# A change to a kernel

A Trainium2 kernel in raw Bass. Each change is traced through the code before it is run; then its result is given, and at the end why.

## The inputs

From the reference program:

~~~python
kernel_name = 'mk_gnn_ffn_d1_gnn_r8_61dbb5'
~~~

The reference program's inputs, by name, type and shape:

~~~text
x: float32 [1250, 512]
src: int32 [41250]
dst: int32 [41250]
L0_gnn_W1: float32 [128, 512]
L0_gnn_b1: float32 [128]
L0_gnn_W2: float32 [64, 128]
L0_gnn_b2: float32 [64]
L0_gnn_Wd1: float32 [128, 64]
L0_gnn_bd1: float32 [128]
L0_gnn_Wd2: float32 [256, 128]
L0_gnn_bd2: float32 [256]
L0_gnn_Wd3: float32 [512, 256]
L0_gnn_bd3: float32 [512]
L0_ffn_expert_weights: float32 [512, 2]
L0_ffn_expert_indices: int32 [512, 2]
L0_ffn_w1: float32 [8, 512, 256]
L0_ffn_w2: float32 [8, 256, 512]
~~~

## The kernel

This version passes the check below. Parts that the changes do not touch are left out, as marked.

~~~python
from contextlib import ExitStack
import concourse.bass as bass
from concourse import mybir
ALU = mybir.AluOpType
ACT = mybir.ActivationFunctionType
AX = mybir.AxisListType
F32 = mybir.dt.float32
BF16 = mybir.dt.bfloat16
FP16 = mybir.dt.float16
F32R = mybir.dt.float32r
I32 = mybir.dt.int32
P = 128
# ... lines 13 to 15 left out
def gnn_moe(nc, x, src, dst, W1T, b1, W2T, b2, Wd1T, bd1, Wd2T, bd2, Wd3T, bd3, gate_w, gate_i,
# ... lines 17 to 24 left out
    CH = ceil_div(N, P)
    TAIL = N - (CH - 1) * P
    NP = CH * P
    TC = T // P
# ... lines 29 to 42 left out
    NPW = NP + 24
# ... lines 44 to 49 left out
    NWIN = ceil_div(NP, SLOW)
# ... lines 51 to 56 left out
    assert CH * WIDE_LAST <= 512 and T % P == 0 and ROWS <= P and N + WIDE_LAST <= NPW and NWIN * SLOW == NP and STEP * CH <= 256
# ... lines 58 to 66 left out
    FINAL = [NBATCH - 1 - (NP - WIDE_LAST - P * (c + 1)) // ADVANCE for c in range(CH - 1)]
    COUNTED = [b + BUILD_BANKS - 1 for b in FINAL[0:EARLY]]
    assert FULL_BATCHES % BUILD_BANKS == 0 and JUDGED < PROJECTED[2] < COUNTED[0] and COUNTED[-1] < FULL_BATCHES
    SPANS = [(a, min(512, NP - a)) for a in range(0, NP, 512)]
    CHUNKS = [(a // P, (a + n) // P) for a, n in SPANS]
    assert len(SPANS) == 3 and SPANS[0][1] == T
    ctx = ExitStack()
    with ctx:
# ... lines 75 to 83 left out
        bank = [ctx.enter_context(nc.psum_tensor(f"bank{i}", [P, 512], F32)) for i in range(8)]
# ... lines 85 to 101 left out
        at2, at2_r = sb2("at2", [P, CH, NP], BF16, "at2_r")
        at_flat = at[:, :, :].rearrange("p c n -> p (c n)").bitcast(F32)
        at2_flat = at2[:, :, :].rearrange("p c n -> p (c n)").bitcast(F32)
# ... lines 105 to 107 left out
        hi_row = at2_flat[0:ROWS, 2 * rowlen:3 * rowlen].bitcast(I32)
        lo_row = at2_flat[0:ROWS, 3 * rowlen:3 * rowlen + rowlen // 2].bitcast(BF16)
        key_row = at2_flat[0:ROWS, 3 * rowlen + rowlen // 2:4 * rowlen].bitcast(BF16)
        carry_row = at2_flat[0:ROWS, 4 * rowlen:4 * rowlen + P // 2].bitcast(BF16)
        falls = at2_flat[0:ROWS, 5 * rowlen:6 * rowlen]
        frow = at2_flat[0:ROWS, 6 * rowlen:8 * rowlen].rearrange("p (k e) -> p k e", k=2)
        y1t = at2_flat[:, 0:NP]
        y2t = at2_flat[:, NP:3 * NP].rearrange("p (k n) -> p k n", k=2)
        W_HI = 3
        w1_len, w2_len = KD * FF, KF * D
        w_hi = at_r[:, 0:W_HI * (w1_len + w2_len)].rearrange("p (b n) -> p b n", b=W_HI)
        w_hi_more = at2_r[:, 4 * D:4 * D + w1_len + w2_len]
        hidden = at2_r[:, 0:4 * KF * T].rearrange("p (b h k t) -> p b h k t", b=2, h=2, k=KF)
        w1_lo = ew1_r[:, :].rearrange("p (e k n) -> p e k n", e=NE, k=KD)
        w2_lo = ew2_r[:, :].rearrange("p (e k n) -> p e k n", e=NE, k=KF)
        RING_LEN = max(RING * BATCH * (P + COLS), 5 * NP + J * SLOTS)
        ring, ring_r = sb2("ring", [P, RING_LEN], BF16, "ring_r")
        n_src = RING * BATCH * P
        hot_src = ring[:, 0:n_src].rearrange("p (r t n) -> p r t n", r=RING, t=BATCH)
# ... lines 127 to 134 stand in the diff
        xn2t_lo = ring_r[:, 0:KD * T].rearrange("p (k t) -> p k t", k=KD)
        h_raw = ring_flat[:, KD * T:KD * T + H_RAW * T].rearrange("p (b t) -> p b t", b=H_RAW)
        TP = NBATCH * BATCH
        lo2 = sb("lo2", [P, TP, 2], FP16)
        key2 = sb("key2", [P, TP, 2], FP16)
        hot_carry = sb("hot_carry", [P, FULL_BATCHES, CH], BF16)
        next_first = sb("next_first", [ROWS, 1], I32)
        first_f = sb("first_f", [ROWS, ROWG + 1])
        last_f = sb("last_f", [ROWS, ROWG + 1])
        firsts = sb("firsts", [1, NBATCH * BG])
        column_i = sb("column_i", [1, NBATCH], I32)
        lowest = sb("lowest", [1, NBATCH])
        shift = sb("shift", [1, NBATCH * BG])
        PACKED_BITS = 6
        PACKED = 1 << PACKED_BITS
        WORDS = 1
        kept_shift = sb("kept_shift", [1, NBATCH * BG])
        high_pair = sb("high_pair", [1, NBATCH])
        carry2 = sb("carry2", [P, FULL_BATCHES, 2], FP16)
        shift_i = sb("shift_i", [1, NBATCH * WORDS], I32)
        NV = 3 * ROWG + 2
        viol = sb("viol", [ROWS, NV])
        NZ = FULL_BATCHES + 3
        first_viol = sb("first_viol", [1, NZ + NV])
        n_viol = sb("n_viol", [1, 1])
        slow_i = sb("slow_i", [1, 1], I32)
        base_t = sb("base_t", [P, 1])
        xnt, xnt_r = sb2("xnt", [P, KD, NP], F32, "xnt_r")
        xnt_flat = xnt[:, :, :].rearrange("p k n -> p (k n)")
        h1t = xnt_flat[:, 0:NP]
        zt = xnt_flat[:, NP:2 * NP]
# ... lines 166 to 171 stand in the diff
        XG = 3
        xg = ring_flat[:, 0:XG * 2 * D].rearrange("p (b h n) -> p b h n", b=XG, h=2)
        hs_raw = ring_flat[:, XG * 2 * D:XG * 2 * D + KF * SLOTS].rearrange("p (k t) -> p k t", k=KF)
        hs_part = ring_flat[:, XG * 2 * D + KF * SLOTS:XG * 2 * D + 2 * KF * SLOTS].rearrange("p (k t) -> p k t", k=KF)
        hs = at2_r[:, 4 * NP:4 * NP + 4 * KF * SLOTS].rearrange("p (b h k t) -> p b h k t", b=2, h=2, k=KF)
        x2_more = at2_flat[:, 3 * NP:3 * NP + 2 * D].rearrange("p (b n) -> p b n", b=2)
        KEPT = 3
        y_out = [at2_flat[:, o:o + 2 * D].rearrange("p (h n) -> p h n", h=2) for o in (0, 2 * D, 8 * D)]
        rank_hot = ring[:, 5 * NP:5 * NP + J * SLOTS].rearrange("p (j n) -> p j n", j=J)
        skey = xn[:, :, :].rearrange("p a n -> p (a n)")[:, 0:3 * TP].rearrange("p (k t) -> p k t", k=3)
        hi_win = ring_flat[:, BATCH * P // 2:BATCH * P // 2 + TP]
        iota_slots = sb("iota_slots", [P, SLOTS], FP16)
        iota_dst = sb("iota_dst", [P, COLS], FP16)
        iota_chunk = sb("iota_chunk", [P, CH], FP16)
        before = sb("before", [P, P], BF16)
        VALUES = 5
        value = sb("value", [P, J, VALUES], BF16)
        chosen_value = sb("chosen_value", [P, J, VALUES, NE], BF16)
        repeats = sb("repeats", [P, TC])
# ... lines 191 to 281 left out
        s_hsb = sem("s_hsb")
# ... lines 283 to 303 left out
        s_p1 = sem("s_p1")
        s_p2 = sem("s_p2")
        s_agg1 = sem("s_agg1")
        s_agg1s = sem("s_agg1s")
# ... lines 308 to 312 left out
        s_q1 = sem("s_q1")
        s_q2 = sem("s_q2")
        s_q2_pad = sem("s_q2_pad")
        s_agg2 = sem("s_agg2")
# ... lines 317 to 382 left out
        def by_tile(of, a, b):
            return of[:, a * ROWT:b * ROWT].rearrange("p (r t) k -> p t r k", t=ROWT)
        def by_row(of, a, b):
            return of[:, 0:TILES].rearrange("p (t r) -> p t r", t=ROWT)[:, :, a:b].unsqueeze(3).to_broadcast(
# ... lines 387 to 406 left out
        def own_blocks(of, width):
            step = width + P
            flat = of[:, :, :].rearrange("p c n -> p (c n)")
# ... lines 410 to 419 left out
        def _(sp):
# ... lines 421 to 457 left out
            with sp.If(dense != 0):
# ... lines 459 to 465 left out
            with sp.If(sparse != 0):
                for i, rows in enumerate((xn, x2_more)):
# ... lines 468 to 476 left out
        def _(pool):
# ... lines 478 to 489 left out
            nc.gpsimd.iota(lowest[:, :], pattern=[[ADVANCE, NBATCH]], base=NP - WIDE_LAST - ADVANCE * (NBATCH - 1),
# ... lines 491 to 514 left out
            pool.wait_ge(s_shift, 1)
            nc.gpsimd.tensor_scalar(first_viol[:, 0:FULL_BATCHES], shift[:, BG - 1:FULL_BATCHES * BG:BG],
                                    float(WIDE - WINDOW), None, ALU.is_gt).then_inc(s_first_viol, 1)
            nc.gpsimd.tensor_scalar(first_viol[:, FULL_BATCHES:FULL_BATCHES + 1], shift[:, GROUPS - 1:GROUPS],
                                    float(WIDE - WINDOW), None, ALU.is_gt).then_inc(s_first_viol, 1)
            nc.gpsimd.tensor_scalar(first_viol[:, FULL_BATCHES + 1:FULL_BATCHES + 2], firsts[:, 0:1],
                                    0.0, None, ALU.is_gt).then_inc(s_first_viol, 1)
            nc.gpsimd.tensor_scalar(first_viol[:, FULL_BATCHES + 2:FULL_BATCHES + 3],
                                    firsts[:, FULL_BATCHES * BG:FULL_BATCHES * BG + 1],
                                    float(NP - WIDE_LAST), None, ALU.is_lt).then_inc(s_first_viol, 1)
            nc.gpsimd.iota(expert_no[:, :], pattern=[[1, NE]], base=0, channel_multiplier=0,
                           allow_small_or_imprecise_dtypes=True).then_inc(s_const, 1)
            nc.gpsimd.iota(value[:, :, 0], pattern=[[0, J]], base=1, channel_multiplier=1,
                           allow_small_or_imprecise_dtypes=True).then_inc(s_const, 1)
            nc.gpsimd.iota(value[:, :, 1].rearrange("p (c k) -> p c k", k=TOPK), pattern=[[P, TC], [0, TOPK]], base=0,
                           channel_multiplier=0, allow_small_or_imprecise_dtypes=True).then_inc(s_const, 1)
            nc.gpsimd.iota(slot_no[:, :, :].rearrange("p i (a b) -> p i a b", b=2), pattern=[[P, 2], [0, NE // 2], [SLOTS, 2]],
                           base=0, channel_multiplier=1, allow_small_or_imprecise_dtypes=True).then_inc(s_const, 1)
            nc.gpsimd.memset(slot[:, 1], 0.0).then_inc(s_const, 1)
            nc.gpsimd.memset(chosen2[:, J], 0.0).then_inc(s_const, 1)
# ... lines 535 to 541 stand in the diff
            pool.wait_ge(s_agg2, len(SPANS))
            for e in range(2):
                for w, hi in zip(weights(e), weights_hi(e)):
                    nc.gpsimd.tensor_copy(hi, w).then_inc(s_whi, 1)
            with pool.If(sparse != 0):
                def gather(e):
                    if e >= XG:
                        pool.wait_ge(s_xgT, 2 * (e - XG + 1))
                    nc.gpsimd.indirect_dma_start(xg[:, e % XG, 0], None, x2_rows,
                                                 bass.IndirectOffsetOnAxis(from_i[:, 0, e:e + 1].bitcast(mybir.dt.uint32), 0)
                                                 ).then_inc(s_gathered[e % XG], 16)
                    nc.gpsimd.indirect_dma_start(xg[0:MORE, e % XG, 1], None, x2_rows,
                                                 bass.IndirectOffsetOnAxis(from_i[0:MORE, 1, e:e + 1].bitcast(mybir.dt.uint32), 0)
                                                 ).then_inc(s_gathered[e % XG], 16)
                def add_to_tokens(e):
                    for i, n, ready, earlier in ((0, P, s_y, e - 2), (1, MORE, s_y_more, e - 1)):
                        if earlier >= 0:
                            pool.wait_ge(s_added[earlier % 2], 32 * (earlier // 2 + 1))
                        pool.wait_ge(ready, e + 1)
                        nc.gpsimd.indirect_dma_start(out,
                                                     bass.IndirectOffsetOnAxis(to_i[0:n, i, e:e + 1].bitcast(mybir.dt.uint32), 0),
                                                     y_out[e % KEPT][0:n, i], None, compute_op=ALU.add
# ... lines 564 to 574 left out
            with pool.If(dense != 0):
# ... lines 576 to 581 left out
        def _(dve):
# ... lines 583 to 600 left out
            v.scalar_tensor_tensor(lo_row, hi_row, -float(P // STEP), i_src, ALU.mult, ALU.add).then_inc(s_lo_row, 1)
            dve.wait_ge(s_first_f, 1)
            for g in range(ROWG):
                v.scalar_tensor_tensor(key_row[:, g * glen:(g + 1) * glen], i_dst[:, g * glen:(g + 1) * glen], first_f[:, g:g + 1],
                                       hi_row[:, g * glen:(g + 1) * glen], ALU.subtract, ALU.add).then_inc(s_key_row, 1)
            def keep_keys(a, b):
                return v.tensor_copy(by_tile(key2, a, b), by_row(bank[3], a, b))
            def one_hots(slot, lo, key, tiles=BATCH):
                for hot, of, n, lanes in ((hot_src, lo, P, iota_slots), (hot_dst, key, COLS, iota_dst)):
                    last = v.tensor_tensor(hot[:, slot, 0:tiles].rearrange("p t (n a) -> p t n a", a=2),
                                           lanes[:, 0:n].rearrange("p (n a) -> p n a", a=2).unsqueeze(1)
                                           .to_broadcast([P, tiles, n // 2, 2]),
                                           of.unsqueeze(2).to_broadcast([P, tiles, n // 2, 2]),
# ... lines 614 to 617 left out
            v.scalar_tensor_tensor(carry_row, i_dst[:, rowlen - P:], first_f[:, ROWG:], hi_row[:, rowlen - P:],
                                   ALU.subtract, ALU.add).then_inc(s_carry_row, 1)
# ... lines 620 to 630 left out
            link(v.scalar_tensor_tensor(high_pair[:, :], kept[3], float(PACKED), kept[2], ALU.mult, ALU.add))
            v.scalar_tensor_tensor(shift_i[:, :], high_pair[:, :], float(PACKED), kept[1], ALU.mult, ALU.add).then_inc(s_first, 1)
# ... lines 633 to 637 left out
            for b in range(NBATCH):
# ... lines 639 to 661 left out
                if b == CENTRED:
                    dve.wait_ge(s_colsum, 1)
                    v.scalar_tensor_tensor(w1c[:, :, 0:HID], bank[7][:, 0:HID].unsqueeze(1).to_broadcast([P, KD, HID]),
                                           -1.0 / D, w1t_sb[:, :, :], ALU.mult, ALU.add).then_inc(s_w1c, 1)
            slow = is_slow(dve)
            with dve.If(slow != 0):
# ... lines 668 to 672 left out
                v.memset(skey[:, 0, TILES:TP], -float(2 * NP)).then_inc(s_gen_begin, 1)
                v.memset(hi_win[:, TILES:TP], 0.0).then_inc(s_gen_begin, 1)
                dve.wait_ge(s_gen_rowT, 1)
                for to, of in ((skey[:, 0], bank[0]), (hi_win, bank[1])):
                    v.tensor_copy(to[:, 0:TILES].rearrange("p (r t) -> p t r", t=ROWT),
                                  of[:, 0:TILES].rearrange("p (t r) -> p t r", t=ROWT)).then_inc(s_gen_begin, 1)
                dve.wait_ge(s_gen_begin, 5)
                steps = 7
                with dve.Fori(0, NWIN) as w:
# ... lines 682 to 689 left out
                    again(v.scalar_tensor_tensor(skey[:, 1], skey[:, 1], 1.0, hi_win, ALU.add, ALU.add))
                    again(v.tensor_tensor(skey[:, 1], skey[:, 1], skey[:, 2], ALU.mult))
                    again(v.tensor_scalar(key2[:, :, :], skey[:, 1].unsqueeze(2).to_broadcast([P, TP, 2]), -1.0, None, ALU.add))
                    v.tensor_scalar(base_t[:, :], base_t[:, :], float(SLOW), None, ALU.add).then_inc(s_gen_dve, 1)
                    with dve.Fori(0, NBATCH) as b:
                        dve.wait_ge(s_gen_dve, w * steps + steps)
                        dve.wait_ge(s_gen_used, w * NBATCH + b + 1)
                        one_hots(0, lo2[:, bass.ds(b * BATCH, BATCH)], key2[:, bass.ds(b * BATCH, BATCH)]).then_inc(s_gen_ready, 1)
                    dve.wait_ge(s_gen_at, w + 1)
                    v.tensor_tensor(at2[:, :, bass.ds(w * SLOW, SLOW)],
                                    bank[0][:, 0:COLS].rearrange("p (c n) -> p c n", c=CH)[:, :, 0:SLOW],
                                    at[:, :, bass.ds(w * SLOW, SLOW)], ALU.subtract).then_inc(s_gen_at2, 1)
                dve.wait_ge(s_gen_at2, NWIN)
                dve.wait_ge(s_deg, 1)
                kept = ring[:, 0:NP].rearrange("p (c n) -> p c n", c=CH)
                swaps = list(zip(own_blocks(at, NPW), own_blocks(at2, NP), (kept[:, 0:CH - 1], kept[:, CH - 1:])))
# ... lines 706 to 715 left out
            def add_own(blocks):
                n = blocks.shape[1]
                return v.tensor_tensor(blocks, blocks, ident_bf[:, :].unsqueeze(1).to_broadcast([P, n, P]), ALU.add)
            dve.wait_ge(s_hsb, CH)
# ... lines 720 to 723 left out
            def degree_roots(a, b, of):
                link(v.tensor_scalar(deg_std[:, 0, a:b], of[:, a:b], 1.0, None, ALU.add))
                v.scalar_tensor_tensor(deg_std[:, 1, a:b], var[:, a:b], EPS, deg_std[:, 0, a:b], ALU.add,
# ... lines 727 to 740 left out
            for i, (a, b) in enumerate(HALVES):
                for c in range(a, b):
                    dve.wait_ge(s_p0, c + 1)
                    last = v.scalar_tensor_tensor(rest[:, c], h_sb[:, c, 0:HID], norm_col[:, c:c + 1], part[:, 0, c],
                                                  ALU.mult, ALU.subtract)
                last.then_inc(s_r0, 1)
            for i, (a, b) in enumerate(HALVES):
                dve.wait_ge(s_p1, i + 1)
                v.tensor_tensor(part[:, 2, a:b], rest[:, a:b], part[:, 1, a:b], ALU.subtract).then_inc(s_p2, 1)
# ... lines 750 to 754 left out
            for k in range(TOPK):
                last = v.scalar_tensor_tensor(late[:, :, k], gif[:, :, 1 - k], 1.0, gif[:, :, k], ALU.add, ALU.is_equal)
# ... lines 757 to 765 left out
            v.tensor_tensor(weight[:, :, 0], weight[:, :, 0], gw_sb[:, :, 0], ALU.add)
# ... lines 767 to 787 left out
            v.tensor_tensor(loads[:, 0], loads[:, 0], loads[:, 1], ALU.add)
            route(v.tensor_reduce(rank2[:, :, :], ranks[:, :, :, :], AX.X, ALU.add))
            v.tensor_reduce(load[:, 1:2], loads[:, 0], AX.X, ALU.max)
            route(v.scalar_tensor_tensor(rank[:, :], late_j, float(SLOTS - 1), rank2[:, :, 0], ALU.mult, ALU.add))
# ... lines 792 to 799 left out
            def scale_sum1(i):
                a, n = SPANS[i]
                dve.wait_ge(s_dinv_row, i + 1)
                dve.wait_ge(s_agg1, i + 1)
                v.tensor_tensor(h1t[:, a:a + n], bank[4 + i][:, 0:n], dinv_row[:, a:a + n], ALU.mult).then_inc(s_agg1s, 1)
            def scale_h2(i):
                a, b = CHUNKS[i]
                dve.wait_ge(s_h2, i + 1)
                v.tensor_tensor(g2[:, a:b], bank[H2_BANK[i]][:, 0:(b - a) * LAT].rearrange("p (c n) -> p c n", n=LAT),
                                dinv_col[:, a:b].unsqueeze(2).to_broadcast([P, b - a, LAT]), ALU.mult).then_inc(s_g2, 1)
            def rest_h2(i):
                a, b = CHUNKS[i]
                dve.wait_ge(s_g2, i + 1)
                dve.wait_ge(s_q0, i + 1)
                v.tensor_tensor(rest2[:, a:b], g2[:, a:b], part2[:, a:b, 0:LAT], ALU.subtract).then_inc(s_q0r, 1)
            def third_h2(i):
                a, b = CHUNKS[i]
                dve.wait_ge(s_q0r, i + 1)
                dve.wait_ge(s_q1, i + 1)
                v.tensor_tensor(part3[:, a:b, 0:LAT], rest2[:, a:b], part2[:, a:b, LAT:2 * LAT], ALU.subtract).then_inc(s_q2, 1)
            def add_bias(a, b):
# ... lines 821 to 838 stand in the diff
            v.tensor_copy(slot[0:MORE, 1].rearrange("p v e -> p (v e)"),
                          bank[0][0:MORE, VALUES * NE:2 * VALUES * NE]).then_inc(s_slots, 1)
            dve.wait_ge(s_slots, 2)
            v.tensor_tensor(slot_weight[:, :, :], slot[:, :, 2], slot[:, :, 3], ALU.add).then_inc(s_slots, 1)
            v.tensor_scalar(slot_free[:, :, :], slot[:, :, 0], 0.0, None, ALU.is_equal).then_inc(s_slots, 1)
            v.tensor_tensor(slot_token[:, :, :], slot[:, :, 0], slot[:, :, 1], ALU.add).then_inc(s_slots, 1)
            dve.wait_ge(s_slots, 5)
            v.tensor_tensor(slot_weight[:, :, :], slot_weight[:, :, :], slot[:, :, 4], ALU.add).then_inc(s_slot_weight, 1)
            v.scalar_tensor_tensor(slot_token[:, :, :], slot_free[:, :, :], float(T + 1), slot_token[:, :, :],
                                   ALU.mult, ALU.add).then_inc(s_slots, 1)
            v.tensor_tensor(slot_free[:, :, :], slot_free[:, :, :],
                            slot_no[:, :, :], ALU.mult).then_inc(s_slots, 1)
            dve.wait_ge(s_slots, 7)
            v.tensor_scalar(from_i[:, :, :], slot_token[:, :, :], -1.0, None, ALU.add).then_inc(s_from_i, 1)
# ... lines 853 to 862 stand in the diff
            def second_parts(e, slots=W_HI, only=None):
                for i, (w, hi, lo) in enumerate(zip(weights(e), weights_hi(e, slots), weights_lo(e))):
                    if only is not None and i != only:
                        continue
                    v.tensor_tensor(lo, w, hi.bitcast(F32), ALU.subtract).then_inc(s_wlo, 1)
            def hidden_rest(i):
                e, k = divmod(i, KF)
                dve.wait_ge(s_hhi, i + 1)
                v.tensor_tensor(hidden[:, e % 2, 1, k], h_raw[:, i % H_RAW], hidden[:, e % 2, 0, k].bitcast(F32),
                                ALU.subtract).then_inc(s_hlo, 1)
            def tokens_rest(c):
                dve.wait_ge(s_xn2t, c + 1)
                v.tensor_tensor(xn2t_lo[:, :, c * P:(c + 1) * P], bank[2 + c % 2][:, :].rearrange("p (k n) -> p k n", k=KD),
                                xn2t[:, :, c * P:(c + 1) * P].bitcast(F32), ALU.subtract).then_inc(s_xn2l, 1)
            def sum_rows(c):
                dve.wait_ge(s_xb, c + 1)
                dve.wait_ge(s_d3, c + 1)
                v.tensor_tensor(x_sb[:, c], x_sb[:, c], bank[4 + c % 4][:, 0:D], ALU.add).then_inc(s_x2, 1)
            for c in range(CH - 1):
# ... lines 882 to 894 left out
                if c == TC - 1:
                    dve.wait_ge(s_rstd2, 2)
                    for t in range(2, TC):
                        v.tensor_scalar(normal(t), x_sb[:, t], rstd[:, 0, t:t + 1], rstd[:, 1, t:t + 1], ALU.mult,
                                        ALU.add).then_inc(s_xn2_more, 1)
# ... lines 900 to 903 left out
            with dve.If(sparse != 0):
# ... lines 905 to 910 left out
                def sum_hidden(e):
# ... lines 912 to 914 left out
                    for m in range(KF):
                        dve.wait_ge(s_hs_part, KF * e + m + 1)
                        v.tensor_tensor(hs_raw[:, m], bank[2 + m][:, 0:SLOTS], hs_part[:, m],
                                        ALU.add).then_inc(s_hs_sum, 1)
# ... lines 919 to 943 left out
            with dve.If(dense != 0):
# ... lines 945 to 951 left out
                v.tensor_tensor(gate[:, :, :], gate_part[:, 0], gate_part[:, 1], ALU.add).then_inc(s_gate, 1)
# ... lines 953 to 957 left out
                for e in range(NE):
                    if e + 2 < NE:
                        weights_rest(e + 2)
                    for c in range(TC):
# ... lines 962 to 965 left out
                        v.scalar_tensor_tensor(x_sb[:, c], bank[4 + i % 4][:, 0:D], gate[:, c, e:e + 1], x_sb[:, c],
                                               ALU.mult, ALU.add).then_inc(s_acc, 1)
# ... lines 968 to 970 left out
        def _(act):
# ... lines 972 to 1002 left out
            def keep_h(c):
                act.wait_ge(s_h, c + 1)
                nc.scalar.copy(h_sb[:, c], bank[6][:, 0:HID + 1]).then_inc(s_hsb, 1)
            def columns(b, n, wide=WIDE):
                return nc.values_load_multi_w_load_instructions(
                    column_i[0:1, bass.ds(b, n)], engines=[act.engine], min_val=0, max_val=NPW - wide,
                    skip_runtime_bounds_check_because="columns are kept in the matrix when they are made")[1]
            def place(b, j, column, wide=WIDE):
# ... lines 1011 to 1013 left out
                nc.scalar.copy(at[:, :, bass.ds(column, wide)],
                               bank[j][:, 0:CH * wide].rearrange("p (c n) -> p c n", c=CH)).then_inc(s_placed, 1)
            act.wait_ge(s_column, 1)
            for b in range(FULL_BATCHES):
                if b % BUILD_BANKS == 0:
                    column = columns(b, BUILD_BANKS)
                if b == FULL_BATCHES - 1:
                    last_column = columns(FULL_BATCHES, 1, WIDE_LAST)[0]
                    slow = is_slow(act)
# ... lines 1023 to 1034 left out
            with act.If(slow != 0):
                with act.Fori(0, NWIN) as w:
                    act.wait_ge(s_gen_sum, w + 1)
                    nc.scalar.copy(at[:, :, bass.ds(w * SLOW, SLOW)],
# ... lines 1039 to 1044 left out
            act.wait_ge(s_hsb, CH)
            for c in range(CH):
                if c == SECOND_ROOTS:
                    take_roots(1, EARLY, CH)
                if c == EARLY:
                    act.wait_ge(s_dinv, 2)
                nc.scalar.activation(part[:, 0, c], h_sb[:, c, 0:HID], ACT.Copy, scale=norm_col[:, c:c + 1]).then_inc(s_p0, 1)
            for i, (a, b) in enumerate(HALVES):
                act.wait_ge(s_r0, i + 1)
                nc.scalar.copy(part[:, 1, a:b], rest[:, a:b]).then_inc(s_p1, 1)
            for i, (a, n) in enumerate(SPANS):
                act.wait_ge(s_dinvT, i + 1)
                nc.scalar.copy(dinv_row[:, a:a + n], bank[i][:, 0:n]).then_inc(s_dinv_row, 1)
            def finish_h1(i):
                a, n = SPANS[i]
                act.wait_ge(s_agg1s, i + 1)
                nc.scalar.activation(h1t[:, a:a + n], h1t[:, a:a + n], ACT.Relu, bias=b1_sb[:, :]).then_inc(s_h1t, 1)
            def first_h2(i):
                a, b = CHUNKS[i]
                act.wait_ge(s_g2, i + 1)
                nc.scalar.copy(part2[:, a:b, 0:LAT], h_sb[:, a:b, 0:LAT]).then_inc(s_q0, 1)
            def second_h2(i):
                a, b = CHUNKS[i]
# ... lines 1068 to 1080 stand in the diff
                act.wait_ge(s_agg2s, i + 1)
                nc.scalar.activation(zt[:, a:a + n], zt[:, a:a + n], ACT.Identity, bias=b2_sb[:, :]).then_inc(s_zt, 1)
            def finish_y1(i):
                a, n = SPANS[i]
                act.wait_ge(s_d1, i + 1)
                nc.scalar.activation(y1t[:, a:a + n], bank[D1_BANK[i]][:, 0:n], ACT.Relu, bias=bd1_sb[:, :]).then_inc(s_y1, 1)
            def finish_y2(i):
                a, n = SPANS[i]
                for k in range(2):
                    act.wait_ge(s_d2, 2 * i + k + 1)
                    nc.scalar.activation(y2t[:, k, a:a + n], bank[D2_BANKS[i][k]][:, 0:n], ACT.Relu,
                                     bias=bd2_sb[:, k:k + 1]).then_inc(s_y2, 1)
            def normalise_tokens(c):
                nc.scalar.activation(normal(c), x_sb[:, c], ACT.Identity, scale=rstd[:, 0, c:c + 1],
                                     bias=rstd[:, 1, c:c + 1]).then_inc(s_xn2, 1)
            def keep_tokens(c):
                act.wait_ge(s_xn2T, c + 1)
                nc.scalar.copy(xn2t[:, :, c * P:(c + 1) * P],
                               bank[2 + c % 2][:, :].rearrange("p (k n) -> p k n", k=KD)).then_inc(s_xn2t, 1)
            dense, sparse = is_path(act, 0), is_path(act, 1)
# ... lines 1101 to 1119 left out
            with act.If(sparse != 0):
# ... lines 1121 to 1166 left out
            with act.If(dense != 0):
# ... lines 1168 to 1181 left out
        def _(pe):
            mm = nc.tensor.matmul
            pe.wait_ge(s_early, NEARLY)
            for i in range(WARM):
                mm(bank[i % BUILD_BANKS][:, 0:CH * WIDE], ones_bf[:, :], zeros_bf[:, 0:1].to_broadcast([P, CH * WIDE]),
# ... lines 1187 to 1189 left out
            for g in range(ROWG):
                last = mm(bank[1][0:1, g:GROUPS:ROWG], first_f[:, g:g + 1], ident[0:ROWS, 0:ROWS], start=True, stop=True)
            last.then_inc(s_firstT, 1)
            pe.wait_ge(s_lo_row, 1)
            for t in range(ROWT):
                last = mm(bank[2][:, t * ROWS:(t + 1) * ROWS], lo_row[:, t * P:(t + 1) * P], ident_bf[0:ROWS, 0:ROWS],
                          start=True, stop=True)
            last.then_inc(s_loT, 1)
            for t in range(ROWT):
                pe.wait_ge(s_key_row, t // GROUP + 1)
                last = mm(bank[3][:, t * ROWS:(t + 1) * ROWS], key_row[:, t * P:(t + 1) * P], ident_bf[0:ROWS, 0:ROWS],
# ... lines 1201 to 1203 left out
            mm(bank[6][:, 0:FULL_BATCHES], carry_row, ident_bf[0:ROWS, 1:2 * FULL_BATCHES:2],
               start=True, stop=True).then_inc(s_carryT, 1)
            def column_sums():
                pe.wait_ge(s_w1, 16)
                for k in range(KD):
                    last = mm(bank[7][:, 0:HID], one[:, 0:1].to_broadcast([P, P]), w1t_sb[:, k],
                              start=(k == 0), stop=(k == KD - 1))
                last.then_inc(s_colsum, 1)
            def sum_violations():
# ... lines 1213 to 1215 left out
                mm(bank[7][0:1, 256:256 + NV], one[0:ROWS, :], viol[:, :], start=True, stop=True).then_inc(s_violT, 1)
# ... lines 1217 to 1225 left out
            def project(c):
# ... lines 1227 to 1229 left out
                pe.wait_ge(s_hsb, c)
                for k in range(KD):
                    last = mm(bank[6][:, 0:HID + 1], xnt[:, k, c * P:(c + 1) * P], w1c[:, k],
                              start=(k == 0), stop=(k == KD - 1))
                last.then_inc(s_h, 1)
            def packed_shifts(b, n):
                return nc.values_load_multi_w_load_instructions(
                    shift_i[0:1, bass.ds(b * WORDS, n)], engines=[pe.engine], min_val=0, max_val=PACKED ** (BG - 1) - 1,
                    skip_runtime_bounds_check_because="shifts are kept in the window when they are made")[1]
            def sum_batch(b, j, words, wide=WIDE, tiles=BATCH):
# ... lines 1240 to 1245 left out
                if ends:
                    mm(acc, ident_bf[:, :], zeros_bf[:, 0:1].to_broadcast([P, CH * wide]), start=True, stop=False)
# ... lines 1248 to 1250 left out
                for t in range(tiles):
                    to = acc[:, :, bass.ds(shifts[t // GROUP - 1], WINDOW)] if t >= GROUP else acc[:, :, 0:WINDOW]
                    last = mm(to, hot_src[:, j, t], hot_dst[:, j, t], start=(t == 0 and not ends),
                              stop=(first and t == tiles - 1), skip_group_check=not ends)
                if not first:
                    if isinstance(b, int) and b == 1:
                        pe.wait_ge(s_carry, 1)
                    last = mm(acc[:, :, 0], hot_src[:, (j - 1) % RING, BATCH - 1],
                              hot_carry[:, bass.ds(b - 1, 1)].rearrange("p a c -> p (a c)"), start=False, stop=True,
                              skip_group_check=not ends)
                last.then_inc(s_summed, 1)
            def degrees(counts, c):
                for s in range(CH):
                    last = mm(bank[7][:, c:c + 1], counts[:, s, c * P:(c + 1) * P], ones_bf[:, 0:1],
                              start=(s == 0), stop=(s == CH - 1))
                return last
            def more_degrees(sums, counts, c):
                for s in range(CH):
                    last = mm(sums[:, bass.ds(c, 1)], counts[:, s, bass.ds(c * P, P)], ones_bf[:, 0:1],
                              start=False, stop=(s == CH - 1), skip_group_check=True)
                return last
            def clear_degrees(sums, a, b):
                mm(sums[:, a:b], ident_bf[:, :], zeros_bf[:, a:b], start=True, stop=True)
            pe.wait_ge(s_first, 1)
            for b in range(FULL_BATCHES):
# ... lines 1276 to 1279 left out
                if b == FULL_BATCHES - 2:
                    last_words = packed_shifts(FULL_BATCHES, 1)
                    slow = is_slow(pe)
# ... lines 1283 to 1299 left out
            with pe.If(slow != 0):
# ... lines 1301 to 1309 left out
                with pe.Fori(0, NWIN) as w:
                    pe.wait_ge(s_gen_free, w + 1)
                    mm(bank[0][:, 0:COLS], ident_bf[:, :], zeros_bf[:, :], start=True, stop=False)
                    with pe.Fori(0, NBATCH) as b:
                        pe.wait_ge(s_gen_ready, w * NBATCH + b + 1)
                        for t in range(BATCH):
                            last = mm(bank[0][:, 0:COLS], hot_src[:, 0, t], hot_dst[:, 0, t], start=False, stop=False)
                        last.then_inc(s_gen_used, 1)
                    mm(bank[0][:, 0:COLS], ident_bf[:, :], zeros_bf[:, :], start=False, stop=True).then_inc(s_gen_sum, 1)
                    pe.wait_ge(s_gen_at2, w + 1)
                    pe.sem_inc(s_gen_free, 1)
                clear_degrees(bank[7], 0, EARLY)
                with pe.Fori(0, EARLY) as c:
                    more_degrees(bank[7], at, c)
                    more_degrees(bank[7], at2, c)
                with pe.Fori(EARLY, CH) as c:
                    more_degrees(bank[1], at2, c)
            more_degrees(bank[1], at, EARLY)
            pe.wait_ge(s_placed, NBATCH)
            more_degrees(bank[1], at, CH - 1).then_inc(s_deg, 1)
            def spread_dinv():
                for i, (a, b) in enumerate(CHUNKS):
                    for c in range(a, b):
# ... lines 1333 to 1339 stand in the diff
                        a, n = SPANS[i]
# ... lines 1341 to 1368 stand in the diff
                    pe.wait_ge(s_p0, s + 1)
                else:
                    pe.wait_ge(s_p1 if k == 1 else s_p2, 1 if s < HALF else 2)
            def product_h2(i):
                a, b = CHUNKS[i]
                pe.wait_ge(s_h1t, i + 1)
                if i == 2:
                    pe.wait_ge(s_g2, 1)
                for c in range(a, b):
                    last = mm(bank[H2_BANK[i]][:, (c - a) * LAT:(c - a + 1) * LAT], h1t[:, c * P:(c + 1) * P], w2t_sb[:, :],
                              start=True, stop=True)
                last.then_inc(s_h2, 1)
            def rank_assignments():
                pe.wait_ge(s_chosen, 1)
                wide = 2 * NE
                mm(bank[7][:, 0:(J + 1) * wide], before[:, :], chosen2[:, :, :, :].rearrange("p j h e -> p (j h e)"),
                   start=True, stop=False)
                for j in range(J):
                    last = mm(bank[7][:, (j + 1) * wide:(J + 1) * wide].rearrange("p (a e) -> p a e", e=wide), ones_bf[:, :],
                              chosen2[:, j].rearrange("p h e -> p (h e)").unsqueeze(1).to_broadcast([P, J - j, wide]),
                              start=False, stop=(j == J - 1))
                last.then_inc(s_ranks, 1)
            def spread_and_rank():
                spread_dinv()
                rank_assignments()
            def rows_of_slots():
                pe.wait_ge(s_rank_hot, J)
                pe.wait_ge(s_value, 1)
                for a, b, at_col in ((0, P, 0), (P, SLOTS, VALUES * NE)):
                    for j in range(J):
# ... lines 1399 to 1411 stand in the diff
                    pe.wait_ge(s_q1, span + 1)
                else:
                    pe.wait_ge(s_q2, span + 1)
                    pe.wait_ge(s_q2_pad, 1)
            def decode1(i):
                a, n = SPANS[i]
                pe.wait_ge(s_zt, i + 1)
                if i == 2:
                    pe.wait_ge(s_y1, 1)
                mm(bank[D1_BANK[i]][:, 0:n], wd1t_sb[:, :], zt[:, a:a + n], start=True, stop=True).then_inc(s_d1, 1)
            def decode2(i):
                a, n = SPANS[i]
                pe.wait_ge(s_y1, i + 1)
                for k in range(2):
                    if i == 1:
                        pe.wait_ge(s_y2, k + 1)
                    mm(bank[D2_BANKS[i][k]][:, 0:n], wd2t_sb[:, k * P:(k + 1) * P], y1t[:, a:a + n], start=True,
                       stop=True).then_inc(s_d2, 1)
            def decode3(c):
                pe.wait_ge(s_y2, 2 * (c * P // 512) + 2)
                if c == 0:
                    pe.wait_ge(s_agg2s, len(SPANS))
                if c >= 4:
                    pe.wait_ge(s_x2, c - 3)
                for k in range(2):
                    last = mm(bank[4 + c % 4][:, 0:D], y2t[:, k, c * P:(c + 1) * P], wd3t_sb[:, k], start=(k == 0), stop=(k == 1))
                last.then_inc(s_d3, 1)
            def transpose_tokens(c):
                pe.wait_ge(s_xn2 if c < 2 else s_xn2_more, c % 2 + 1)
                if c < 2:
                    pe.wait_ge(s_y2, 6)
                else:
                    pe.wait_ge(s_xn2l, c - 1)
# ... lines 1445 to 1451 stand in the diff
                decode3(c)
            decode1(2)
            decode2(1)
            decode2(2)
            for c in range(TC, CH - 1):
                decode3(c)
            def product(acc, lhs, rhs, cuts):
                passes = [(k, a, b) for k in range(cuts) for a, b in ((0, 0), (0, 1), (1, 0))]
                for i, (k, a, b) in enumerate(passes):
                    last = mm(acc, lhs(a, k), rhs(b, k), start=(i == 0), stop=(i == len(passes) - 1))
                return last
            with pe.If(sparse != 0):
                def transpose_gathered(e):
                    pe.wait_ge(s_gathered[e % XG], 32 * (e // XG + 1))
                    for i in range(2):
                        if e >= 1:
                            pe.wait_ge(s_xg_lo, 2 * (e - 1) + i + 1)
                        for k in range(2 * i, 2 * i + 2):
                            o = (k - 2 * i) * SLOTS
# ... lines 1471 to 1474 left out
                def up_slots(e):
# ... lines 1476 to 1478 left out
                    for m in range(KF):
# ... lines 1480 to 1482 left out
                        for k in range(KD):
                            mm(acc[:, 0:2 * SLOTS], w1_hi[:, k, m * P:(m + 1) * P],
                               xg_t[:, e % 2, k].rearrange("p h t -> p (h t)"), start=(k == 0), stop=False)
                        for k in range(KD):
                            last = mm(acc[:, 0:SLOTS], w1_lo[:, e, k, m * P:(m + 1) * P], xg_t[:, e % 2, k, 0],
                                      start=False, stop=(k == KD - 1))
                        last.then_inc(s_up_sp, 1)
                def down_slots(e):
                    w2_hi = weights_hi(e, W_HI + 1)[1].rearrange("p (k n) -> p k n", k=KF)
                    pe.wait_ge(s_hs_lo, e + 1)
                    for i, (a, b) in enumerate(((0, P), (P, SLOTS))):
# ... lines 1494 to 1509 left out
            with pe.If(dense != 0):
# ... lines 1511 to 1559 left out
~~~

## The check

Each version is built for the chip and then run in the instruction-level simulator with its race detector on. The run must end, and the outputs must be finite and agree with the reference within bounds. A version can fail by a data race, a semaphore race, a deadlock, NaN or inf, wrong values, a read of memory that it has not written, or a refusal by the build. The simulator fills memory that was never written with NaN and refuses most reads of bytes that still belong to an earlier tile. The race detector takes semaphore waits and drains, with what follows from them, as order. Queue order serves between TensorE's matmuls and transposes, except in the row-tile case below; on another engine it does not order a compute instruction's write after an earlier compute instruction's read, whatever the distance. It also counts as data races, when nothing orders them, two engines on one PSUM bank and 32-partition quadrant, reads included; two matmuls from different row tiles of one tiling mode into one bank and quadrant; and two Pool instructions in which different Q7 cores both read or both write the same 16 partitions, the cores being counted from each operand's start partition. A wait on an engine's compute instruction covers its earlier compute instructions. Most reads of SBUF or PSUM bytes last written under another tensor's name are refused, padding included.

## Change 1, to the kernel above

~~~diff
--- before.py
+++ after.py
@@ -127,8 +127,6 @@
         hot_dst = ring[:, n_src:n_src + RING * BATCH * COLS].rearrange("p (r t n) -> p r t n", r=RING, t=BATCH)
         part = ring[:, 0:3 * NP].rearrange("p (k c n) -> p k c n", k=3, c=CH)
         rest = ring[:, 3 * NP:5 * NP].bitcast(F32).rearrange("p (c n) -> p c n", c=CH)
-        part2 = ring[:, 0:NP].rearrange("p (c n) -> p c n", c=CH)
-        part3 = ring[:, NP:2 * NP].rearrange("p (c n) -> p c n", c=CH)
         rest2 = rest[:, :, 0:LAT]
         H_RAW = 3
         ring_flat = ring[:, :].bitcast(F32)
@@ -166,6 +164,9 @@
         xg_t = xnt_r[:, 2 * NP:2 * NP + 4 * KD * SLOTS].rearrange("p (b k h t) -> p b k h t", b=2, h=2, k=KD)
         xn2t = xnt_r[:, 2 * NP:2 * NP + KD * T].rearrange("p (k t) -> p k t", k=KD)
         dinv_row = xnt_flat[:, 2 * NP:3 * NP]
+        second_parts_at = xnt_flat[:, 3 * NP:4 * NP].bitcast(BF16)
+        part2 = second_parts_at[:, 0:NP].rearrange("p (c n) -> p c n", c=CH)
+        part3 = second_parts_at[:, NP:2 * NP].rearrange("p (c n) -> p c n", c=CH)
         xn = sb("xn", [P, 2, D])
         SWEPT = 4
         sweep = xn[:, :, :].rearrange("p a n -> p (a n)").bitcast(BF16).rearrange("p (i n) -> p i n", i=SWEPT)
@@ -535,7 +536,7 @@
             nc.gpsimd.affine_select(out=before[:, :], in_=ones_bf[:, :], compare_op=ALU.is_gt, fill=0.0, base=0,
                                     pattern=[[1, P]], channel_multiplier=-1).then_inc(s_const, 1)
             nc.gpsimd.memset(b2_sb[:, :], 0.0).then_inc(s_const, 1)
-            pool.wait_ge(s_agg1, len(SPANS))
+            pool.wait_ge(s_hsb, CH)
             nc.gpsimd.memset(part3[:, :, LAT:], 0.0).then_inc(s_q2_pad, 1)
             dense, sparse = is_path(pool, 0), is_path(pool, 1)
             pool.wait_ge(s_ew, 16 * 2 * NE)
@@ -821,18 +822,17 @@
                 dve.wait_ge(s_wg, 16 * NWG)
                 for c in range(a, b):
                     v.tensor_tensor(x_sb[:, c], x_sb[:, c], bd3_sb[:, :], ALU.add).then_inc(s_xb, 1)
-            add_bias(0, TC)
             scale_sum1(0)
+            scale_h2(0)
+            rest_h2(0)
             scale_sum1(1)
-            scale_h2(0)
+            third_h2(0)
             scale_sum1(2)
-            rest_h2(0)
             scale_h2(1)
-            third_h2(0)
+            rest_h2(1)
             scale_h2(2)
-            rest_h2(1)
+            third_h2(1)
             rest_h2(2)
-            third_h2(1)
             third_h2(2)
             dve.wait_ge(s_rows_sum, 1)
             v.tensor_copy(slot[:, 0].rearrange("p v e -> p (v e)"), bank[0][:, 0:VALUES * NE]).then_inc(s_slots, 1)
@@ -853,10 +853,11 @@
             v.scalar_tensor_tensor(to_i[:, :, :], slot_token[:, :, :], -1.0, slot_free[:, :, :], ALU.add,
                                    ALU.add).then_inc(s_to_i, 1)
             dense, sparse = is_path(dve, 0), is_path(dve, 1)
-            add_bias(TC, CH)
+            add_bias(0, CH - 2)
             for i, (a, n) in enumerate(SPANS):
                 dve.wait_ge(s_agg2, i + 1)
                 v.tensor_tensor(zt[:, a:a + n], bank[4 + i][:, 0:n], dinv_row[:, a:a + n], ALU.mult).then_inc(s_agg2s, 1)
+            add_bias(CH - 2, CH)
             def weights_rest(e):
                 dve.wait_ge(s_whi, 2 * (e + 1))
                 second_parts(e)
@@ -1068,13 +1069,13 @@
                 act.wait_ge(s_q0r, i + 1)
                 nc.scalar.copy(part2[:, a:b, LAT:2 * LAT], rest2[:, a:b]).then_inc(s_q1, 1)
             finish_h1(0)
+            first_h2(0)
+            second_h2(0)
             finish_h1(1)
-            first_h2(0)
             finish_h1(2)
-            second_h2(0)
             first_h2(1)
+            second_h2(1)
             first_h2(2)
-            second_h2(1)
             second_h2(2)
             def finish_z(i):
                 a, n = SPANS[i]
@@ -1333,7 +1334,7 @@
                         last = mm(bank[i][:, (c - a) * P:(c - a + 1) * P], dinv_col[:, c:c + 1].to_broadcast([P, P]), ident[:, :],
                                   start=True, stop=True)
                     last.then_inc(s_dinvT, 1)
-            def neighbours(parts, wait_part, done, after_span, after_first=None):
+            def neighbours(parts, wait_part, done, after_pass, after_first=None, at_chunk=None):
                 last_k = len(parts) - 1
                 def add(k, s, spans):
                     for i in spans:
@@ -1341,28 +1342,30 @@
                         last = mm(bank[4 + i][:, 0:n], parts[k][:, s], at[:, s, a:a + n],
                                   start=(k == 0 and s == 0), stop=(k == last_k and s == CH - 1))
                     return last
-                for k in range(last_k):
-                    for s in range(CH):
-                        wait_part(k, s)
-                        add(k, s, range(len(SPANS)))
-                    if k == 0:
-                        with pe.If(slow != 0):
-                            for kk in range(len(parts)):
-                                wait_part(kk, CH - 1)
-                            with pe.Fori(0, CH) as s:
-                                for of in parts:
-                                    for i, (a, n) in enumerate(SPANS):
-                                        mm(bank[4 + i][:, 0:n], of.rearrange("p c n -> p (c n)")[:, bass.ds(s * P, P)],
-                                           at2[:, :, :].rearrange("p c n -> p (c n)")[:, bass.ds(s * NP + a, n)],
-                                           start=False, stop=False)
-                        if after_first:
-                            after_first()
+                for s in range(CH):
+                    if at_chunk:
+                        at_chunk(s)
+                    wait_part(0, s)
+                    add(0, s, range(len(SPANS)))
+                with pe.If(slow != 0):
+                    for kk in range(len(parts)):
+                        wait_part(kk, CH - 1)
+                    with pe.Fori(0, CH) as s:
+                        for of in parts:
+                            for i, (a, n) in enumerate(SPANS):
+                                mm(bank[4 + i][:, 0:n], of.rearrange("p c n -> p (c n)")[:, bass.ds(s * P, P)],
+                                   at2[:, :, :].rearrange("p c n -> p (c n)")[:, bass.ds(s * NP + a, n)],
+                                   start=False, stop=False)
+                if after_first:
+                    after_first()
                 for i in range(len(SPANS)):
-                    for s in range(CH):
-                        wait_part(last_k, s)
-                        last = add(last_k, s, [i])
-                    last.then_inc(done, 1)
-                    after_span(i)
+                    for k in range(1, last_k + 1):
+                        for s in range(CH):
+                            wait_part(k, s)
+                            last = add(k, s, [i])
+                        if k == last_k:
+                            last.then_inc(done, 1)
+                        after_pass(i, k)
             def wait_part1(k, s):
                 if k == 0:
                     pe.wait_ge(s_own, 1 if s < EARLY else 3)
@@ -1399,13 +1402,19 @@
                         last = mm(bank[0][0:b - a, at_col:at_col + VALUES * NE], rank_hot[:, j, a:b],
                                   chosen_value[:, j].rearrange("p v e -> p (v e)"), start=(j == 0), stop=(j == J - 1))
                 last.then_inc(s_rows_sum, 1)
-            neighbours([part[:, 0], part[:, 1], part[:, 2]], wait_part1, s_agg1,
-                       lambda i: product_h2(0) if i == 1 else None, spread_and_rank)
-            product_h2(1)
-            product_h2(2)
+            def second_layer(i, k):
+                if i == 1 and k == 1:
+                    product_h2(0)
+                if i == 2 and k == 2:
+                    product_h2(1)
+            neighbours([part[:, 0], part[:, 1], part[:, 2]], wait_part1, s_agg1, second_layer, spread_and_rank)
             dense, sparse = is_path(pe, 0), is_path(pe, 1)
             pe.wait_ge(s_dinv_row, len(SPANS))
             rows_of_slots()
+            pe.wait_ge(s_agg1s, len(SPANS))
+            def last_product(s):
+                if s == CHUNKS[2][0]:
+                    product_h2(2)
             def wait_part2(k, s):
                 span = s * P // 512
                 if k == 0:
@@ -1445,7 +1454,7 @@
                 for k in range(KD):
                     last = nc.tensor.transpose(bank[2 + c % 2][:, k * P:(k + 1) * P], normal(c)[:, k * P:(k + 1) * P], ident[:, :])
                 last.then_inc(s_xn2T, 1)
-            neighbours([part2, part3], wait_part2, s_agg2, lambda i: decode1(0) if i == 1 else None)
+            neighbours([part2, part3], wait_part2, s_agg2, lambda i, k: decode1(0) if i == 1 else None, at_chunk=last_product)
             decode2(0)
             decode1(1)
             for c in range(TC):
~~~

### Trace

1. The hunks in order.
- `part2` and `part3` leave `ring[:, 0:2*NP]`.
- They become BF16 views of `xnt_flat[:, 3*NP:4*NP]`.
- Pool's wait before the `part3` pad memset becomes `s_hsb >= CH` instead of `s_agg1 >= 3`.
- DVE drops `add_bias(0, TC)` in front of `scale_sum1(0)` and interleaves its second-layer steps differently.
- DVE now runs `add_bias(0, CH - 2)` before the `s_agg2` loop and `add_bias(CH - 2, CH)` after it.
- ACT interleaves `first_h2`/`second_h2` with `finish_h1`.
- PE's `neighbours` runs all later passes of a span before the next span, with hooks `after_pass` and `at_chunk`.
- `product_h2(0)` moves to (i=1, k=1) and `product_h2(1)` to (i=2, k=2). `product_h2(2)` moves inside the second layer, and a wait `s_agg1s >= 3` is added.
- `decode1(0)` uses the new hook.

2. Size and name of the new views. `bank[2 + c % 2][:, :]` is split into KD blocks of P, so KD = 4 and `xnt_flat` has 4*NP floats. The quarter 3NP..4NP holds 2*NP BF16 values, exactly two views of NP. Slices `0:LAT` and `LAT:2*LAT` fill a chunk of `part2`; `part3` has its upper columns from Pool's memset. The PE reads use the name `xnt`, which is also the name of the writes. Nothing is unwritten here.

3. Are the old bytes of `xnt` still being read when they are overwritten? Their readers are `project(c)` matmuls, which end with `s_h`. `keep_h` waits `s_h >= c + 1` and then increments `s_hsb`. Pool waits `s_hsb >= CH`, so all projections are done. The ACT write of `part2` comes after `act.wait_ge(s_hsb, CH)`. That closes it.

4. Does a later tensor overlap too early? `xn2t` covers 2NP..2NP+2048 floats, which passes 3NP because NP <= 1536. `keep_tokens` writes it after `s_xn2T`, and those transposes follow the second `neighbours` on PE. A wait on a TensorE matmul or transpose covers the earlier ones, so the reads of `part2`/`part3` are finished. `xg_t` likewise follows gathered transposes issued later.

5. `rest2` still lies in `ring` at 3NP. `rest_h2(0)` overwrites values that DVE read for `part[:, 2]`. It first waits `s_g2 >= 1`, an increment of a DVE instruction after those reads, which covers them. ACT's reads ended at `s_p1`, which DVE awaited. No race.

6. First-layer PE order. Pass 0 covers every chunk and all three banks 4, 5, 6, starting each with `start=True` at s=0. Then span 0 gets k=1, 2 and `s_agg1` becomes 1; span 1 gives 2; span 2 gives 3. `stop` falls on k=2, s=CH-1 in each bank. The sums hold the same terms as before.

7. Deadlock question. `product_h2(0)` needs `s_h1t >= 1`, which needs `s_agg1 >= 1`, already given. DVE does `scale_sum1(0)`, `scale_h2(0)`, `rest_h2(0)`; ACT supplies `s_q0` = 1. DVE's `third_h2(0)` needs `s_q1` = 1 from ACT's `second_h2(0)`, which needs only `s_q0r` = 1. PE's `product_h2(1)` needs `s_h1t` = 2, from ACT's `finish_h1(1)` after `scale_sum1(1)`. The wait `s_agg1s >= 3` is met by `scale_sum1(2)`, ahead of `scale_h2(1)`.

8. Middle and last trips of the second layer. s=0..3 need `s_q1` = 1; s=4..7 need 2, which come from `rest_h2(1)` before DVE reaches `scale_h2(2)`. At s=8 `last_product` issues `product_h2(2)`, giving `s_h2` = 3; then `s_g2`, `s_q0`, `s_q0r` and `s_q1` reach 3. No cycle. The slow branch waits only after s=CH-1, so it is also served.

9. Could `product_h2(2)` destroy an open accumulator in banks 4..6? `H2_BANK` is left out. In the passing order the second `neighbours` could start bank 4 at `s_q1 >= 1` without `s_g2 >= 3`, so `H2_BANK[2]` in those banks would already have raced. The same reasoning excludes bank 0, which `rows_of_slots` writes. The printed order thus keeps it out of those banks, and `s_g2 >= 1` guards its reuse.

10. First-layer results in banks 4..6 against new second-layer writes: previously `s_q1 >= 1` implied `scale_sum1(2)`. It no longer does, and the added `pe.wait_ge(s_agg1s, len(SPANS))` restores it.

11. `add_bias`: its block holds `dve.wait_ge(s_wg, 16 * NWG)`. What did that wait cover where it stood? It preceded `scale_sum1(0)`, so every `s_agg1s` increment carried completion of all `s_wg` DMAs. ACT's `finish_h1` waits only `s_agg1s` and reads `bias=b1_sb`. PE's `product_h2` waits only `s_h1t` (plus `s_g2` at i=2) and reads `w2t_sb`. Neither consumer has a load wait of its own.

12. After the change the first printed `s_wg` wait on DVE stands behind `third_h2(2)`. So `s_agg1s` = 1 no longer carries it through the printed lines. Later users are covered: `finish_z` with `b2_sb` and `decode1` with `wd1t_sb` wait on `s_agg2s`/`s_zt`, after `add_bias(0, CH - 2)`. Exposed are `b1_sb` on ACT and `w2t_sb` on PE. The Trainium skill's DMA page states that only the full completion semaphore shows that data has landed, so elapsed time does not order the load.

13. Could another wait cover them? On PE everything from `spread_dinv` to the second layer is printed and has no load wait. On ACT everything from `act.wait_ge(s_hsb, CH)` to `finish_h1` is printed and has none either. The load lines and the earlier parts of both engines, plus some DVE routing lines, are left out; which semaphore `b1_sb` and `w2t_sb` use is not printed. `s_w1` is 16, one DMA, already used for `w1t_sb`, and `s_wg` counts several.

14. `s_xb` still counts chunks in order 0..CH-1, and `sum_rows(c)` waits `c + 1` after both calls. No value changes there.

15. Weighing. The relocated buffers, bank reuse and interleaving close, the riskiest of them at `pool.wait_ge(s_hsb, CH)` and `s_agg1s >= 3`. What remains is the transitive order lost with the early `s_wg` wait: ACT's read of `b1_sb` would be met first, then PE's of `w2t_sb`, against their loading DMAs. The forecast is a data race, held with moderate confidence since an omitted earlier wait could cover it.

Verdict before the run: it fails with a data race (chance of passing: 46 in 100).

### Result

The version passed the check. It also gave the right result on a Trainium2 chip.

## Why change 1 passed

A near version failed with a data race:

~~~text
RaceCondition: Single-core race (core 0)
WRITE(ring) without proper synchronization with prior op READ(ring) which is PE instruction #665, but this WRITE is only synchronized with PE instructions through #664.
Prior Instruction I-4175 :  PE Matmult wait:S[s_p1]>=1 out=[dt.float32@bank6_set:[[512, 128], [1, 256]]] in=[dt.bfloat16@at_set+1024:[[13040, 128], [1, 256]], dt.bfloat16@ring_set+1280:[[7680, 128], [1, 128]]] start_tensor_calc=False stop_tensor_calc=False tile_size=(128, 128) tile_position=(0, 0) 
[cut]
~~~

From that version to this one:

~~~diff
--- before.py
+++ after.py
@@ -128,6 +128,4 @@
         part = ring[:, 0:3 * NP].rearrange("p (k c n) -> p k c n", k=3, c=CH)
         rest = ring[:, 3 * NP:5 * NP].bitcast(F32).rearrange("p (c n) -> p c n", c=CH)
-        part2 = ring[:, 0:NP].rearrange("p (c n) -> p c n", c=CH)
-        part3 = ring[:, NP:2 * NP].rearrange("p (c n) -> p c n", c=CH)
         rest2 = rest[:, :, 0:LAT]
         H_RAW = 3
@@ -167,4 +165,7 @@
         xn2t = xnt_r[:, 2 * NP:2 * NP + KD * T].rearrange("p (k t) -> p k t", k=KD)
         dinv_row = xnt_flat[:, 2 * NP:3 * NP]
+        second_parts_at = xnt_flat[:, 3 * NP:4 * NP].bitcast(BF16)
+        part2 = second_parts_at[:, 0:NP].rearrange("p (c n) -> p c n", c=CH)
+        part3 = second_parts_at[:, NP:2 * NP].rearrange("p (c n) -> p c n", c=CH)
         xn = sb("xn", [P, 2, D])
         SWEPT = 4
@@ -536,5 +537,5 @@
                                     pattern=[[1, P]], channel_multiplier=-1).then_inc(s_const, 1)
             nc.gpsimd.memset(b2_sb[:, :], 0.0).then_inc(s_const, 1)
-            pool.wait_ge(s_agg1, len(SPANS))
+            pool.wait_ge(s_hsb, CH)
             nc.gpsimd.memset(part3[:, :, LAT:], 0.0).then_inc(s_q2_pad, 1)
             dense, sparse = is_path(pool, 0), is_path(pool, 1)
~~~

The fragile place is the reordered first-layer pass. `for k in range(1, last_k + 1)` now sits inside the span loop, so span 2 reads `part[:, 1]` only after `s_agg1` has reached 2. DVE meanwhile runs `scale_sum1(1)`, which waits for `s_agg1 >= 2`, and then `third_h2(0)`, which writes `part3`.

With `part3` at `ring[:, NP:2 * NP]`, that write lands on `part[:, 1]`. The message shows the read: `ring_set+1280`, with NP = 1280, is chunk 0 of `part[:, 1]`. Moving columns from 1024, width 256 and bank 6 make it span 2, k = 1. PE #664 fits the last matmul of span 1, the one `s_agg1 = 2` reports. The writer is not named. Of the writes that the repair moves, only Pool's pad memset and `third_h2(0)` touch chunk 0 of `part3`. The memset waits for `s_agg1 >= 3` in the near version, which leaves `third_h2(0)`.

The rule comes from the message and the check: a write needs semaphore waits or drains, with what follows from them, that cover another engine's earlier read. In the kernel before the change DVE ran `scale_sum1(2)`, waiting for `s_agg1 >= 3`, before `third_h2(0)`.

Here `part2` and `part3` are views of `xnt_flat[:, 3*NP:4*NP]`. Its earlier readers are the `project` matmuls. `keep_h` waits for their `s_h`, and Pool, DVE and ACT wait for `s_hsb >= CH`. The accumulator banks are kept by `pe.wait_ge(s_agg1s, len(SPANS))`. This version also gave the right result on the chip.

The trace in hindsight. Step 12 went wrong in calling `b1_sb` and `w2t_sb` exposed. It took the wait `dve.wait_ge(s_wg, 16 * NWG)` inside `add_bias` as the only cover of their loads, although step 13 itself records that the earlier parts of both engines and some DVE lines are left out. No printed line links those buffers to `s_wg`, so the suspicion had no support strong enough for step 15. The assumption of such a link also underlies the claim in step 12 that later users are covered by `s_wg`. The passing run reports no race on `b1_sb` or `w2t_sb`.

Step 3 tested the new home of the views and closed correctly, but no step asked what the old home would have done. Step 6 counted the new pass order without noting that span 2 still reads `part[:, 1]` after `s_agg1 = 2`. The printed `third_h2(0)`, placed before `scale_sum1(2)`, shows that the move out of `ring` is what makes the new order safe. Step 10 found the matching hazard on the banks and its guard.

To carry over. When a reordering lets a later stage start after only part of an earlier one, check each buffer the later stage overwrites against the reads still to come, in both its old and its new place. A load race should not be forecast from a removed wait unless printed lines tie that semaphore to the buffer and show that no remaining wait covers the load.
